# Strided convolution, two attention layers and top-one mixture of experts

A Trainium2 kernel in raw Bass, and a series of changes to it. Each change is traced through the code, then its result is given.

For each of 16 images the kernel computes a 7x7 stride-3 convolution, two attention layers with layer norms, and a top-one expert layer. `every_image` runs one body per engine, and the convolution, first layer norm and first projections of image `i + 1` are worked into the body of image `i`. The tensor engine writes convolution sums, scores, projections and pieces into the PSUM tensors `T`, `M`, `O` and `CV`; ACT and the DVE empty them, DMAs copy bf16 parts of the queries and keys into `stack`, and Pool fills constant rows and scales the attention outputs. The buffer `big` holds `stack` during attention and `tok`, `hid`, `mask` and `sel` during the expert layer. Engines are ordered by counting semaphores whose thresholds are linear in the image index.

## The inputs

The reference program's inputs, by name, type and shape:

~~~text
x: float32 [16, 128, 60, 108]
L0_tok_W: float32 [128, 6272]
L0_tok_b: float32 [128]
L0_attn_qkv_w: float32 [384, 128]
L0_attn_qkv_b: float32 [384]
L0_attn_out_w: float32 [128, 128]
L0_attn_out_b: float32 [128]
L0_ffn_ln1_g: float32 [128]
L0_ffn_ln1_b: float32 [128]
L0_ffn_Wq: float32 [128, 128]
L0_ffn_bq: float32 [128]
L0_ffn_Wk: float32 [128, 128]
L0_ffn_bk: float32 [128]
L0_ffn_Wv: float32 [128, 128]
L0_ffn_bv: float32 [128]
L0_ffn_Wo: float32 [128, 128]
L0_ffn_bo: float32 [128]
L0_ffn_gate_W: float32 [128, 8]
L0_ffn_gate_b: float32 [8]
L0_ffn_W1: float32 [8, 128, 512]
L0_ffn_b1: float32 [8, 512]
L0_ffn_W2: float32 [8, 512, 128]
L0_ffn_b2: float32 [8, 128]
~~~

## The kernel

This version passes the check below. Parts that the changes do not touch are left out, as marked.

~~~python
from contextlib import ExitStack
import numpy as np
import concourse.bass as bass
from concourse import mybir
F32 = mybir.dt.float32
F32R = mybir.dt.float32r
BF16 = mybir.dt.bfloat16
U16 = mybir.dt.uint16
ALU = mybir.AluOpType
ACT = mybir.ActivationFunctionType
AX = mybir.AxisListType
B, C, HI, WI = 16, 128, 60, 108
KH, STRIDE, PAD = 7, 3, 3
HO, WO = (HI + 2 * PAD - KH) // STRIDE + 1, (WI + 2 * PAD - KH) // STRIDE + 1
TAPS = KH * KH
L = HO * WO
HL = L // 2
H, HD = 8, C // 8
KB = 120
NB = L // KB
GH = 4
NG = H // GH
ATT = 2
STEPS = 2 * NB
GROWS = GH * NB
TILES = 2 * GROWS
ONES_FROM = (0, 2, 6)
ONES = 2 * len(ONES_FROM)
AHEAD = 8
PER_STEP = 5
ROWS1_STEP = 10
PAIRS = ATT * NG * STEPS * 2
NP = 4
OUTS = ATT * NG * 2
E, FF = 8, 4 * C
FB = FF // C
EPS = 1e-5
SCALE = 1.0 / float(HD) ** 0.5
HROWS = HO // 2
XROWS = 37
XCOLS = (WI + 2 * PAD) // STRIDE
ROW0 = (0, 27)
BASE = (0, PAD)
CHUNKS = (((0, 11), (11, 10), (21, 10)), ((27, 11), (38, 11), (49, 11)))
CH = 3
CPI = 2 * CH
RAW_ROWS = 11
BIG_TAPS = 40
TERMS = ((0, 0), (0, 1), (1, 0), (1, 1), (0, 2), (2, 0))
SROWS = HD * len(TERMS)
MAXROW = C - 3
STACK_IN = 16 * len(TERMS)
def slot_uses():
# ... lines 54 to 64 left out
    for e in range(E):
        for f in range(FB):
# ... lines 67 to 69 left out
            if f == 2 and e + 1 < E:
                u += [f"mask{e + 1}"]
    return u + ["gw", "b2"]
T_INDEX = {name: n for n, name in enumerate(slot_uses())}
assert len(T_INDEX) % 2 == 0
T_PER = len(T_INDEX) // 2
def slot(use):
    return T_INDEX[use] % 2
def filled(i, use):
    return i * T_PER + (T_INDEX[use] // 2 + 1)
def before(i, use):
    return i * T_PER + T_INDEX[use] // 2
def pair_no(a, g, s, pair):
    return ((a * NG + g) * STEPS + s) * 2 + pair
LOADS = {
    "mean_w": [C, C], "ident": [C, C], "cos": [C, L], "sin": [C, L], "key": [KB, NB, E], "ones8": [E, C],
    "vecs": [C, 12], "b1": [C, E * FB], "q0": [C, C], "qp0": [C, C], "k0": [C, C], "kp0": [C, C], "v0": [C, C],
    "q1": [C, C], "k1": [C, C], "v1": [C, C], "bv0": [KB, C], "bv1": [KB, C],
    "o0": [C, NG, C], "o1": [C, NG, C], "gate_w": [C, E], "gate_b": [KB, NB, E],
    "w1": [C, E * FF], "w2": [C, E * FB, C], "b2": [E, C],
}
VEC = {n: k for k, n in enumerate(
    ["conv_b", "q0", "qp0", "k0", "kp0", "q1", "k1", "o0", "o1", "ln_g", "ln_b", "eps"])}
FILL = ({"split": 9, "tiles": 24, "rows0": 7, "rows1": TAPS},
        {"mean": 3, "var": 4, "split": 14, "tiles": 13, "rows0": 7, "rows1": TAPS})
PIECES = [(name, hf) for z in "qk" for hf in range(2) for name in (f"{z}0", f"{z}p0")] + [("v0", 0), ("v0", 1)]
EARLY = 2
HIGH_AT, MIDDLE_AT = 11, 15
def build(nc, x, w_conv, sel_rows, consts, out):
    with ExitStack() as ctx:
        def sb(name, shape, dt=F32):
            return ctx.enter_context(nc.sbuf_tensor(name, shape, dt))
        def psum(name, shape):
            return ctx.enter_context(nc.psum_tensor(name, shape, F32))
        def sem(name):
            return ctx.enter_context(nc.semaphore(name))
        T = [psum(f"T{s}", [128, 2, 512]) for s in range(2)]
        M = psum("M", [128, 2, 512])
        O = psum("O", [128, 512])
        CV = psum("CV", [128, 512])
        def halves(ap):
            return ap.rearrange("p (a b) -> p a b", a=2)
        def tv(use):
            return T[slot(use)][:, :, 0:HL]
        wch, wcl = sb("wch", [C, TAPS, C], F32R), sb("wcl", [C, TAPS, C], F32R)
        K = {name: sb(name, shape) for name, shape in LOADS.items()}
        selb = sb("selb", [E, E, C], BF16)
        def vec(name):
            return K["vecs"][:, VEC[name]:VEC[name] + 1]
# ... lines 119 to 123 left out
        qk = sb("qk", [C, 2, L])
        parts = sb("parts", [C, 6, L], BF16)
        V = sb("V", [KB, NB, H, 32])
        rm2, rm = sb("rm2", [KB, GROWS, 2]), sb("rm", [KB, NG * GROWS])
        rmt, rmp = sb("rmt", [GROWS, KB]), sb("rmp", [GROWS, 3, KB], BF16)
        gt, gs = sb("gt", [KB, 6, NB, E]), sb("gs", [KB, 4, NB])
        onehotT, weightT = sb("onehotT", [E, L], BF16), sb("weightT", [E, L])
        P = [parts[:, 2 * n:2 * n + 2, :].rearrange("p a b -> p (a b)").bitcast(F32)[0:KB, :].rearrange(
            "p (j q) -> p j q", j=2) for n in range(3)] + [sq[0:KB, :].rearrange("p (j q) -> p j q", j=2)]
        xc0, sq0, nx0 = (parts[:, 2 * n:2 * n + 2, :].rearrange("p a b -> p (a b)").bitcast(F32) for n in range(3))
        big = sb("big", [128, H * 2 * L], BF16)
        stack = big[:, :].rearrange("p (s h n) -> p s h n", h=H, s=2)
        bigf = big[:, :].bitcast(F32)
        tok = bigf[:, 0:L]
        hid = [bigf[:, (1 + n) * L:(2 + n) * L] for n in range(3)]
        sel = bigf[:, 7 * L:8 * L]
        mask = [big[:, (10 + n) * L:(11 + n) * L] for n in range(2)]
        o_sb, sums = xc[:, 0:HL], xc[:, HL:L]
        on = [qk[:, g, :] for g in range(NG)]
        conv_w_loaded, consts_loaded = sem("conv_w_loaded"), sem("consts_loaded")
        weights_split, cleared = sem("weights_split"), sem("cleared")
        t_full, t_read = [sem(f"t_full{s}") for s in range(2)], [sem(f"t_read{s}") for s in range(2)]
        m_full, m_read = [sem(f"m_full{s}") for s in range(2)], [sem(f"m_read{s}") for s in range(2)]
        o_read = sem("o_read")
        conv_full, conv_read = sem("conv_full"), sem("conv_read")
        raw_in = [sem(f"raw_in{n}") for n in range(2)]
        x_high, x_split = sem("x_high"), sem("x_split")
        sq_ready, log_ready, rstd_ready, n_ready = sem("sq_ready"), sem("log_ready"), sem("rstd_ready"), sem("n_ready")
        stats_full, stats_read = sem("stats_full"), sem("stats_read")
        sq0_ready, rstd0_ready, n0_ready = sem("sq0_ready"), sem("rstd0_ready"), sem("n0_ready")
        piece_full, piece_read = sem("piece_full"), sem("piece_read")
        rope_ready = sem("rope_ready")
        high_ready, rest_ready, mid_ready, low_ready = (sem(f"{n}_ready") for n in ("high", "rest", "mid", "low"))
        ones_ready = sem("ones_ready")
        stacked = [sem(f"stacked{h}") for h in range(H)]
        rowmax_ready, rowmax_part, rowmax_in = sem("rowmax_ready"), sem("rowmax_part"), sem("rowmax_in")
        pv_done = sem("pv_done")
        sums_ready, inverse_ready, on_ready = sem("sums_ready"), sem("inverse_ready"), sem("on_ready")
        tok_ready = sem("tok_ready")
        gate_full, gate_read = sem("gate_full"), sem("gate_read")
        gate_step, gate_exp = sem("gate_step"), sem("gate_exp")
        down_done, acc_read = sem("down_done"), sem("acc_read")
        y_ready, stored = sem("y_ready"), sem("stored")
        held = {nc.vector.engine: sem("held_vector"), nc.gpsimd.engine: sem("held_gpsimd")}
        ALL_CONSTS = 16 * (len(LOADS) + 1)
        def hold(eng):
            eng.sem_inc(held[eng.engine], 1)
        def first(m):
            return isinstance(m, int) and m == 0
        def every_image(eng, body):
            body(0, True, True)
            with eng.Fori(1, B - 2) as i:
                body(i, True, True)
            body(B - 2, True, False)
            body(B - 1, False, False)
        block = ctx.enter_context(nc.Block())
        @block.sync
        def _(sp):
            def load_rows(m, half, chunks=range(CH)):
                for c in chunks:
                    row0, rows = CHUNKS[half][c]
                    n, b = CH * half + c, (CH * half + c) % 2
                    if not (isinstance(m, int) and CPI * m + n < 2):
                        sp.wait_ge(x_split, m * CPI + (n - 1))
                    sp.dma_start(raw[b][:, 0:rows, :], x[m, :, row0:row0 + rows, :]).then_inc(raw_in[b], 16)
            load_rows(0, 0)
            sp.dma_start(bigf[:, 0:BIG_TAPS * C].rearrange("p (t n) -> p t n", n=C),
                         w_conv[:, 0:BIG_TAPS, :]).then_inc(conv_w_loaded, 16)
            sp.dma_start(qk[:, :, :].rearrange("p a b -> p (a b)")[:, 0:(TAPS - BIG_TAPS) * C].rearrange(
                "p (t n) -> p t n", n=C), w_conv[:, BIG_TAPS:TAPS, :]).then_inc(conv_w_loaded, 16)
            for name in LOADS:
                sp.dma_start(K[name][:], consts[name]).then_inc(consts_loaded, 16)
            sp.dma_start(parts[:, :, :].rearrange("p a b -> p (a b)").bitcast(F32)[0:E, 0:E * C],
                         sel_rows).then_inc(consts_loaded, 16)
            load_rows(0, 1)
            load_rows(1, 0)
            def stack_heads(i, a):
                sp.wait_ge(low_ready, i * 2 * ATT + (2 * a + 2))
                for h in range(H):
                    if a == 0 and h == H - 2:
                        sp.wait_ge(stored, i * 16)
                    for r, (qp, kp) in enumerate(TERMS):
                        sp.dma_start(stack[HD * r:HD * (r + 1), :, h, :],
                                     parts[HD * h:HD * (h + 1), qp:4 + kp:3 + kp - qp, :]).then_inc(stacked[h], 16)
            def body(i, next_conv, load_ahead):
                if next_conv:
                    load_rows(i + 1, 1, range(CH - 1))
                sp.wait_ge(y_ready, i)
                stack_heads(i, 0)
                if next_conv:
                    load_rows(i + 1, 1, [CH - 1])
                if load_ahead:
                    load_rows(i + 2, 0, range(CH - 1))
                stack_heads(i, 1)
                if load_ahead:
                    load_rows(i + 2, 0, [CH - 1])
                sp.wait_ge(y_ready, i + 1)
                sp.dma_start(out[i], sel).then_inc(stored, 16)
            every_image(sp, body)
            sp.wait_ge(stored, B * 16)
        @block.tensor
        def _(pe):
            def mm(out_ap, lhsT, rhs, start=True, stop=True, **kw):
                return nc.tensor.matmul(out_ap, lhsT, rhs, start=start, stop=stop, skip_group_check=True, **kw)
            def project(i, use, w, src):
                pe.wait_ge(t_read[slot(use)], before(i, use))
                for hf in range(2):
                    last = mm(T[slot(use)][0:w.shape[-1], hf, 0:HL], w, src[:, hf * HL:(hf + 1) * HL])
                last.then_inc(t_full[slot(use)], 1)
            def conv_tap(m, half, tap):
                if tap == 0:
                    pe.wait_ge(x_split, m * CPI + CH * (half + 1))
                    pe.wait_ge(conv_read, m * 2 + half)
                kh, kw = divmod(tap, KH)
                r0 = BASE[half] + kh
                def window(t):
                    return t[:, r0:r0 + STRIDE * (HROWS - 1) + 1:STRIDE, kw % STRIDE, kw // STRIDE:kw // STRIDE + WO]
                acc = CV[:, 0:HL].rearrange("p (r w) -> p r w", w=WO)
                mm(acc, wch[:, tap, :], window(xh), start=(tap == 0), stop=False)
                mm(acc, wcl[:, tap, :], window(xh), start=False, stop=False)
                last = mm(acc, wch[:, tap, :], window(xl), start=False, stop=(tap == TAPS - 1))
                if tap == TAPS - 1:
                    last.then_inc(conv_full, 1)
            taps = []
            def fill(l, place, n=None):
                floor = TAPS if l == 0 else 0
                for _ in range(max(0, min(FILL[l][place] if n is None else n, len(taps) - floor))):
                    conv_tap(*taps.pop(0))
# ... lines 252 to 259 left out
            def values(i):
                use = "v1"
                pe.wait_ge(t_read[slot(use)], before(i, use))
                for b in range(NB):
                    last = mm(T[slot(use)][0:KB, b // 3, (b % 3) * C:(b % 3 + 1) * C],
                              nx[:, b * KB:(b + 1) * KB], K["v1"][:])
                last.then_inc(t_full[slot(use)], 1)
            def first_mean(m):
                pe.wait_ge(conv_read, m * 2 + 2)
                for hf in range(2):
                    if not first(m):
                        pe.wait_ge(m_read[hf], m * ATT * TILES // 2)
                    last = mm(M[:, hf, 0:HL], K["mean_w"][:], hc[:, hf * HL:(hf + 1) * HL])
                last.then_inc(stats_full, 1)
            def first_variance(m):
                pe.wait_ge(sq0_ready, m + 1)
                for hf in range(2):
                    last = mm(M[:, hf, 0:HL], K["mean_w"][:], sq0[:, hf * HL:(hf + 1) * HL])
                last.then_inc(stats_full, 1)
            def piece(m, n):
                name, hf = PIECES[n]
                if n == 0:
                    pe.wait_ge(n0_ready, m + 1)
                    if not first(m):
                        pe.wait_ge(o_read, m * OUTS)
                pe.wait_ge(piece_read, m * len(PIECES) + n)
                if name == "v0":
                    for b in range(3):
                        t = (3 * hf + b) * KB
                        last = mm(O[0:KB, b * C:(b + 1) * C], nx0[:, t:t + KB], K["v0"][:])
                else:
                    last = mm(O[:, 0:HL], K[name][:], nx0[:, hf * HL:(hf + 1) * HL])
                last.then_inc(piece_full, 1)
            def scores_of(i, a, h, qb, hf, dst):
                return mm(dst[0:KB, hf, 0:HL], stack[0:MAXROW, 0, h, qb * KB:(qb + 1) * KB],
                          stack[0:MAXROW, 1, h, hf * HL:(hf + 1) * HL])
            def head_stacked(i, a, h):
                if a == 0 and h in ONES_FROM:
                    pe.wait_ge(ones_ready, i * ONES + 2 * (ONES_FROM.index(h) + 1))
                pe.wait_ge(stacked[h], i * ATT * STACK_IN + (a + 1) * STACK_IN)
            def max_pair(i, a, n):
                h, qb = divmod(n, NB)
# ... lines 302 to 308 left out
            def max_tile(i, a, n):
# ... lines 310 to 312 left out
                if a == 0 and n < 2:
                    pe.wait_ge(acc_read, i * E)
                    pe.wait_ge(stats_read, (i + 1) * 2)
                pe.wait_ge(m_read[hf], (i * ATT + a) * TILES // 2 + n // 2)
                scores_of(i, a, h, qb, hf, M).then_inc(m_full[hf], 1)
            def max_rows(i, a, g):
# ... lines 319 to 323 left out
                else:
                    pe.wait_ge(rowmax_ready, i * ATT + (a + 1))
                nc.tensor.transpose(T[slot(use)][0:GROWS, 0, 0:KB], rm[:, g * GROWS:(g + 1) * GROWS],
                                    K["ident"][0:KB, 0:KB]).then_inc(t_full[slot(use)], 1)
            def scores(i, a, g, s, pair):
                qh, kb = divmod(s, NB)
                if s == 0 and pair == 0:
                    pe.wait_ge(rowmax_in, i * ATT * NG * 48 + (a * NG + g + 1) * 48)
                use = f"s{a}{g}.{s}.{pair}"
                pe.wait_ge(t_read[slot(use)], before(i, use))
# ... lines 334 to 338 left out
            def weighted(i, a, g, s, n0=0, n1=HL):
                qh, kb = divmod(s, NB)
                if kb == 0:
                    pe.wait_ge(o_read, i * OUTS + ((a * NG + g) * 2 + qh))
                    if (a, g, qh) == (0, 0, 0):
                        pe.wait_ge(piece_read, (i + 1) * len(PIECES))
# ... lines 345 to 353 left out
            def attention(i, a, next_conv):
                fill(a, "split")
                for n in range(GROWS):
                    max_pair(i, a, n)
                    t = FILL[a]["tiles"]
                    fill(a, "tiles", (n + 1) * t // GROWS - n * t // GROWS)
                for n in range(2):
                    max_tile(i, a, n)
                max_rows(i, a, 0)
                for n in range(2, AHEAD):
                    fill(a, "rows0", 1)
                    max_tile(i, a, n)
                fill(a, "rows0", FILL[a]["rows0"] - (AHEAD - 2))
                n = AHEAD
                for s in range(STEPS):
                    for part in range(PER_STEP):
                        if part < 2:
                            scores(i, a, 0, s, part)
                        elif part == 2 and (s - 1) % NB == 0:
                            weighted(i, a, 0, s - 1)
                        elif part < 4 and s and (s - 1) % NB:
                            weighted(i, a, 0, s - 1, *((0, HL // 2), (HL // 2, HL))[part - 2])
                        if n < TILES:
                            max_tile(i, a, n)
                            n += 1
                    if s == ROWS1_STEP:
                        max_rows(i, a, 1)
                weighted(i, a, 0, STEPS - 1)
                fill(a, "rows1")
                for s in range(STEPS):
                    for pair in range(2):
                        scores(i, a, 1, s, pair)
                    if s:
                        weighted(i, a, 1, s - 1)
                weighted(i, a, 1, STEPS - 1)
                if a == 1 and next_conv:
                    first_mean(i + 1)
                use = f"out{a}"
                pe.wait_ge(t_read[slot(use)], before(i, use))
                pe.wait_ge(on_ready, i * OUTS + (a + 1) * NG * 2)
                for hf in range(2):
                    for g in range(NG):
                        last = mm(T[slot(use)][:, hf, 0:HL], K[f"o{a}"][:, g, :], on[g][:, hf * HL:(hf + 1) * HL],
                                  start=(g == 0), stop=(g == NG - 1))
                last.then_inc(t_full[slot(use)], 1)
            def down(i, n):
                e, f = divmod(n, FB)
                if f == 0:
                    pe.wait_ge(acc_read, i * E + e)
                    if e == 0:
                        pe.wait_ge(gate_read, i + 1)
                use = f"h{e}.{f}"
                pe.wait_ge(t_read[slot(use)], filled(i, use))
                for hf in range(2):
                    last = mm(M[:, hf, 0:HL], K["w2"][:, n, :], hid[n % 3][:, hf * HL:(hf + 1) * HL],
                              start=(f == 0), stop=(f == FB - 1))
                last.then_inc(down_done, 1)
# ... lines 411 to 417 left out
            def experts(i, next_conv):
# ... lines 419 to 421 left out
                for hf in range(2):
                    pe.wait_ge(m_read[hf], (i + 1) * ATT * TILES // 2)
                for b in range(NB):
                    last = mm(M[0:KB, 0, b * E:(b + 1) * E], tok[:, b * KB:(b + 1) * KB], K["gate_w"][:])
# ... lines 426 to 447 left out
            def body(i, next_conv, load_ahead):
                taps[:] = [(i + 1, half, tap) for half in range(2) for tap in range(TAPS)] if next_conv else []
                attention(i, 0, next_conv)
                pe.wait_ge(t_read[slot("out0")], filled(i, "out0"))
                layernorm(i, 1, h1)
                pe.wait_ge(n_ready, i * 2 + 1)
                for use in ("q1", "k1"):
                    project(i, use, K[use][:], nx)
                values(i)
                attention(i, 1, next_conv)
                if next_conv:
                    first_variance(i + 1)
                pe.wait_ge(t_read[slot("out1")], filled(i, "out1"))
                layernorm(i, 2, xc)
                if next_conv:
                    for n in range(EARLY):
                        piece(i + 1, n)
                experts(i, next_conv)
# ... lines 466 to 476 left out
        def _(act):
            def evac_conv(m, half):
                act.wait_ge(conv_full, m * 2 + (half + 1))
                nc.scalar.activation(hc[:, half * HL:(half + 1) * HL], CV[:, 0:HL], ACT.Identity,
                                     bias=vec("conv_b")).then_inc(conv_read, 1)
            def layernorm(i, l):
                act.wait_ge(t_read[slot(f"mean{l}")], filled(i, f"mean{l}"))
                nc.scalar.activation(sq[:], xc[:], ACT.Square).then_inc(sq_ready, 1)
                use = f"var{l}"
# ... lines 486 to 496 left out
            def high(i, a):
                if a == 0:
                    act.wait_ge(rope_ready, i * 2 + 2)
                    act.wait_ge(piece_full, (i + 1) * len(PIECES))
                for z, name in enumerate(("q", "k")):
                    if a == 1:
                        use = f"{name}1"
# ... lines 504 to 506 left out
                        act.wait_ge(t_read[slot(use)], filled(i, use))
                    nc.scalar.activation(parts[:, 3 * z, :], qk[:, z, :], ACT.Copy).then_inc(high_ready, 1)
            def middle(i, a):
                for z in range(2):
                    act.wait_ge(rest_ready, i * 2 * ATT + (2 * a + z + 1))
                    nc.scalar.activation(parts[:, 3 * z + 1, :], qk[:, z, :], ACT.Copy).then_inc(mid_ready, 1)
            def rows(i, a, g):
                use = f"rows{a}{g}"
                act.wait_ge(t_full[slot(use)], filled(i, use))
                nc.scalar.activation(rmt[:], T[slot(use)][0:GROWS, 0, 0:KB], ACT.Copy,
                                     scale=-1.0).then_inc(t_read[slot(use)], 1)
            def rows_in(i, a, g):
                act.wait_ge(ones_ready, (i + 1) * ONES)
                act.wait_ge(rowmax_part, i * 20 + (a * NG + g + 1) * 5)
                for part in range(3):
                    dst = stack[MAXROW + part:MAXROW + part + 1, 0, GH * g:GH * (g + 1), :]
                    act.dma_start(dst.rearrange("p h n -> p (h n)").rearrange("p (c q) -> p c q", q=KB), rmp[:, part, :]).then_inc(rowmax_in, 16)
            def exps(i, a, g, s):
                if g == 0 and s == 0:
                    for h in range(H):
                        act.wait_ge(stacked[h], i * ATT * STACK_IN + (a + 1) * STACK_IN)
                for pair in range(2):
                    n, use = pair_no(a, g, s, pair), f"s{a}{g}.{s}.{pair}"
                    act.wait_ge(pv_done, i * PAIRS + max(n - (NP - 1), 0))
                    act.wait_ge(t_full[slot(use)], filled(i, use))
                    nc.scalar.activation(P[n % NP][:, :, :], T[slot(use)][0:KB, :, 0:HL], ACT.Exp,
                                         scale=SCALE).then_inc(t_read[slot(use)], 1)
            def evac_out(i, k):
                act.wait_ge(pv_done, i * PAIRS + (k + 1) * 2 * NB)
                act.wait_ge(on_ready, i * OUTS + k)
                nc.scalar.activation(o_sb, O[:, 0:HL], ACT.Copy).then_inc(o_read, 1)
            def invert_sums(i, k):
                act.wait_ge(sums_ready, i * OUTS + (k + 1))
                nc.scalar.activation(sums, sums, ACT.Ln).then_inc(log_ready, 1)
                act.wait_ge(log_ready, i * OUTS + (k + 1))
                nc.scalar.activation(sums, sums, ACT.Exp, scale=-1.0).then_inc(inverse_ready, 1)
            def attention(i, a, next_conv):
                for g in range(NG):
                    k = (a * NG + g) * 2
                    if g == 0:
                        rows(i, a, 0)
                    rows_in(i, a, g)
                    for s in range(STEPS):
                        exps(i, a, g, s)
                        if s == 1 and g:
                            invert_sums(i, k - 1)
                        if s == NB:
                            evac_out(i, k)
                        if s == NB + 2:
                            invert_sums(i, k)
                        if g == 0 and s == ROWS1_STEP:
                            rows(i, a, 1)
                        if next_conv and (a, g, s) == (1, 1, 2):
                            evac_conv(i + 1, 1)
                    evac_out(i, k + 1)
                invert_sums(i, k + 1)
            def experts(i, next_conv):
                act.wait_ge(n_ready, i * 2 + 2)
                nc.scalar.activation(tok, nx[:], ACT.Identity, bias=vec("ln_b"), scale=vec("ln_g")).then_inc(tok_ready, 1)
                act.wait_ge(gate_step, i * 8 + 2)
                nc.scalar.activation(gt[:, 2], gt[:, 1], ACT.Exp).then_inc(gate_exp, 1)
                for n in range(E * FB):
# ... lines 569 to 583 left out
                    if f == 2 and e + 1 < E:
                        use = f"mask{e + 1}"
                        act.wait_ge(acc_read, i * E + e)
                        act.wait_ge(t_full[slot(use)], filled(i, use))
                        nc.scalar.activation(halves(mask[(e + 1) % 2]), tv(use), ACT.Copy).then_inc(t_read[slot(use)], 1)
            def body(i, next_conv, load_ahead):
                act.preload_act_table_set("natural_log_exp_and_others")
                attention(i, 0, next_conv)
                act.wait_ge(t_read[slot("out0")], filled(i, "out0"))
                if next_conv:
                    evac_conv(i + 1, 0)
                layernorm(i, 1)
                high(i, 1)
                middle(i, 1)
                attention(i, 1, next_conv)
                if next_conv:
                    first_layernorm(i + 1)
                layernorm(i, 2)
                experts(i, next_conv)
# ... lines 603 to 610 left out
        def _(dve):
            def split_rows(m, half):
                dve.wait_ge(conv_full, m * 2 + half)
                for c in range(CH):
                    row0, rows = CHUNKS[half][c]
                    n = CH * half + c
                    b, r = n % 2, PAD + row0 - ROW0[half]
                    dve.wait_ge(raw_in[b], m * 16 * CH + 16 * (n // 2 + 1))
                    src = raw[b][:, 0:rows, :].rearrange("p r (w s) -> p r s w", s=STRIDE)
                    hi = xh[:, r:r + rows, :, 1:1 + WI // STRIDE]
# ... lines 621 to 624 left out
            def centre(i, l, src):
                use = f"mean{l}"
                dve.wait_ge(t_full[slot(use)], filled(i, use))
                nc.vector.tensor_tensor(halves(xc[:]), halves(src[:]), tv(use), ALU.subtract).then_inc(t_read[slot(use)], 1)
            def normalise(i, l):
                dve.wait_ge(rstd_ready, i * 2 + l)
                nc.vector.tensor_tensor(nx[:], xc[:], sq[:], ALU.mult).then_inc(n_ready, 1)
            def first_centre(m):
                dve.wait_ge(stats_full, m * 2 + 1)
                nc.vector.tensor_tensor(halves(xc0), halves(hc[:]), M[:, :, 0:HL], ALU.subtract).then_inc(stats_read, 1)
            def first_normalise(m):
                dve.wait_ge(rstd0_ready, m + 1)
                nc.vector.tensor_tensor(nx0, xc0, sq0, ALU.mult).then_inc(n0_ready, 1)
            def piece(m, n):
                name, hf = PIECES[n]
                at = slice(hf * HL, (hf + 1) * HL)
                if n == 0:
                    dve.wait_ge(n0_ready, m + 1)
                dve.wait_ge(piece_full, m * len(PIECES) + (n + 1))
                if name == "v0":
                    add_value_bias(0, hf, O[0:KB, 0:3 * C]).then_inc(piece_read, 1)
                    return
                z = "qk".index(name[0])
                if z == 1:
                    dve.wait_ge(rope_ready, m * 2 + 1)
                table, dst = ("sin", sq0) if "p" in name else ("cos", xc0)
                nc.vector.scalar_tensor_tensor(dst[:, at], O[:, 0:HL], vec(name), K[table][:, at],
                                               ALU.add, ALU.mult).then_inc(piece_read, 1)
                if n == 4 * z + 3:
                    dve.wait_ge(piece_read, m * len(PIECES) + (n + 1))
                    nc.vector.tensor_tensor(qk[:, z, :], xc0, sq0, ALU.add).then_inc(rope_ready, 1)
            def add_value_bias(a, bank, src):
                for b in range(3):
                    last = nc.vector.tensor_tensor(
                        V[:, 3 * bank + b, :, 0:HD], src[:, b * C:(b + 1) * C].rearrange("p (h d) -> p h d", d=HD),
                        K[f"bv{a}"][:, :].rearrange("p (h d) -> p h d", d=HD), ALU.add)
                return last
            def rest(i, a, z):
                n = i * 2 * ATT + (2 * a + z + 1)
                dve.wait_ge(high_ready, n)
                nc.vector.tensor_tensor(qk[:, z, :], qk[:, z, :], parts[:, 3 * z, :], ALU.subtract).then_inc(rest_ready, 1)
            def low(i, a, z):
                n = i * 2 * ATT + (2 * a + z + 1)
                dve.wait_ge(mid_ready, n)
                nc.vector.tensor_tensor(parts[:, 3 * z + 2, :], qk[:, z, :], parts[:, 3 * z + 1, :],
                                        ALU.subtract).then_inc(low_ready, 1)
            def values(i):
                use = "v1"
                dve.wait_ge(t_full[slot(use)], filled(i, use))
                for bank in range(2):
                    last = add_value_bias(1, bank, T[slot(use)][0:KB, bank, 0:3 * C])
                last.then_inc(t_read[slot(use)], 1)
            def reduce_pair(i, a, n):
                use = f"max{a}.{n}"
                dve.wait_ge(t_full[slot(use)], filled(i, use))
                nc.vector.tensor_reduce(rm[:, n:n + 1], T[slot(use)][0:KB, :, 0:HL], AX.XY,
                                        ALU.max).then_inc(t_read[slot(use)], 1)
            def reduce_tile(i, a, n):
                hf = n % 2
                dve.wait_ge(m_full[hf], (i * ATT + a) * TILES // 2 + (n // 2 + 1))
                nc.vector.tensor_reduce(rm2[:, n // 2, hf:hf + 1], M[0:KB, hf, 0:HL], AX.X, ALU.max).then_inc(m_read[hf], 1)
            def join_halves(i, a):
                for hf in range(2):
                    dve.wait_ge(m_read[hf], (i * ATT + (a + 1)) * TILES // 2)
                nc.vector.tensor_reduce(rm[:, GROWS:2 * GROWS], rm2[:], AX.X, ALU.max).then_inc(rowmax_ready, 1)
            def row_max_parts(i, a, g):
                use = f"rows{a}{g}"
                step = i * 20 + (a * NG + g) * 5
                dve.wait_ge(t_read[slot(use)], filled(i, use))
                for part in range(3):
                    nc.vector.tensor_copy(rmp[:, part, :], rmt[:]).then_inc(rowmax_part, 1)
                    if part < 2:
                        dve.wait_ge(rowmax_part, step + (2 * part + 1))
                        nc.vector.tensor_tensor(rmt[:], rmt[:], rmp[:, part, :], ALU.subtract).then_inc(rowmax_part, 1)
                        dve.wait_ge(rowmax_part, step + (2 * part + 2))
            def spread_sums(i, k):
                dve.wait_ge(o_read, i * OUTS + (k + 1))
                hold(dve)
                nc.vector.stream_shuffle(sums, o_sb, [HD + r % HD for r in range(32)]).then_inc(sums_ready, 1)
            def attention(i, a, next_conv):
                k = a * NG * 2
                for n in range(GROWS):
                    reduce_pair(i, a, n)
                for n in range(2):
                    reduce_tile(i, a, n)
                row_max_parts(i, a, 0)
                for n in range(2, AHEAD):
                    reduce_tile(i, a, n)
                n = AHEAD
                for s in range(STEPS):
                    for _ in range(PER_STEP):
                        if n < TILES:
                            reduce_tile(i, a, n)
                            n += 1
                            if n == TILES:
                                join_halves(i, a)
                    if s == NB + 1:
                        spread_sums(i, k)
                row_max_parts(i, a, 1)
                spread_sums(i, k + 1)
                if a == 0 and next_conv:
                    split_rows(i + 1, 1)
                spread_sums(i, k + 2)
                spread_sums(i, k + 3)
            def add_out(i, a, dst, residual):
                use = f"out{a}"
                dve.wait_ge(t_full[slot(use)], filled(i, use))
                nc.vector.scalar_tensor_tensor(halves(dst[:]), tv(use), vec(f"o{a}"), halves(residual[:]),
                                               ALU.add, ALU.add).then_inc(t_read[slot(use)], 1)
                dve.wait_ge(t_read[slot(use)], filled(i, use))
            def gate(i):
                def per_token(ap):
                    return ap.unsqueeze(2).to_broadcast([KB, NB, E])
                base = i * 8
                dve.wait_ge(gate_full, i + 1)
                nc.vector.tensor_tensor(gt[:, 0], M[0:KB, 0, 0:NB * E].rearrange("p (b e) -> p b e", e=E),
                                        K["gate_b"][:], ALU.add).then_inc(gate_read, 1)
                dve.wait_ge(gate_read, i + 1)
                nc.vector.tensor_reduce(gs[:, 0], gt[:, 0], AX.X, ALU.max).then_inc(gate_step, 1)
                dve.wait_ge(gate_step, base + 1)
                nc.vector.tensor_tensor(gt[:, 1], gt[:, 0], per_token(gs[:, 0]), ALU.subtract).then_inc(gate_step, 1)
                dve.wait_ge(gate_step, base + 2)
                nc.vector.scalar_tensor_tensor(gt[:, 3], gt[:, 1], 0.0, K["key"][:], ALU.is_ge, ALU.mult).then_inc(gate_step, 1)
                dve.wait_ge(gate_step, base + 3)
                nc.vector.tensor_reduce(gs[:, 1], gt[:, 3], AX.X, ALU.max).then_inc(gate_step, 1)
                dve.wait_ge(gate_step, base + 4)
                nc.vector.tensor_tensor(gt[:, 4], gt[:, 3], per_token(gs[:, 1]), ALU.is_equal).then_inc(gate_step, 1)
                dve.wait_ge(gate_exp, i + 1)
                nc.vector.tensor_reduce(gs[:, 2], gt[:, 2], AX.X, ALU.add).then_inc(gate_step, 1)
                dve.wait_ge(gate_step, base + 6)
                nc.vector.reciprocal(gs[:, 3], gs[:, 2]).then_inc(gate_step, 1)
                dve.wait_ge(gate_step, base + 7)
                nc.vector.tensor_tensor(gt[:, 5], gt[:, 4], per_token(gs[:, 3]), ALU.mult).then_inc(gate_step, 1)
            def take_expert(i, e):
                dve.wait_ge(down_done, i * E * FB + (e + 1) * FB)
                if e == 0:
                    dve.wait_ge(stored, i * 16)
                    nc.vector.tensor_copy(halves(sel), M[:, :, 0:HL]).then_inc(acc_read, 1)
                else:
# ... lines 764 to 769 left out
            def finish(i):
                dve.wait_ge(acc_read, (i + 1) * E)
                for use, op in (("gw", ALU.mult), ("b2", ALU.add)):
                    dve.wait_ge(t_full[slot(use)], filled(i, use))
                    nc.vector.tensor_tensor(halves(sel), halves(sel), tv(use), op).then_inc(t_read[slot(use)], 1)
                    dve.wait_ge(t_read[slot(use)], filled(i, use))
                nc.vector.tensor_tensor(sel, sel, h1[:], ALU.add).then_inc(y_ready, 1)
            def body(i, next_conv, load_ahead):
                attention(i, 0, next_conv)
                add_out(i, 0, h1, hc)
                centre(i, 1, h1)
                normalise(i, 1)
                rest(i, 1, 0)
                rest(i, 1, 1)
                values(i)
                low(i, 1, 0)
                low(i, 1, 1)
                attention(i, 1, next_conv)
                if next_conv:
                    first_centre(i + 1)
                add_out(i, 1, xc, nx)
                centre(i, 2, xc)
                if next_conv:
                    first_normalise(i + 1)
                    piece(i + 1, 0)
                normalise(i, 2)
                if next_conv:
                    piece(i + 1, 1)
                gate(i)
                for e in range(E):
                    if next_conv:
                        for n in range(EARLY + FB * e, min(EARLY + FB * (e + 1), len(PIECES))):
                            piece(i + 1, n)
                    take_expert(i, e)
                    if next_conv and e == HIGH_AT // FB:
                        for z in range(2):
                            rest(i + 1, 0, z)
                    if next_conv and e == MIDDLE_AT // FB:
                        for z in range(2):
                            low(i + 1, 0, z)
                    if load_ahead and e == MIDDLE_AT // FB + 1:
                        split_rows(i + 2, 0)
                finish(i)
            dve.wait_ge(cleared, 3)
            split_rows(0, 0)
            dve.wait_ge(conv_w_loaded, 32)
            staged = ((slice(0, BIG_TAPS), bigf[:, 0:BIG_TAPS * C]),
                      (slice(BIG_TAPS, TAPS), qk[:, :, :].rearrange("p a b -> p (a b)")[:, 0:(TAPS - BIG_TAPS) * C]))
            for n, (t, src) in enumerate(staged):
                w = src.rearrange("p (t n) -> p t n", n=C)
                nc.vector.tensor_copy(wch[:, t, :], w)
# ... lines 821 to 831 left out
            for n in range(len(PIECES)):
                piece(0, n)
            for z in range(2):
                rest(0, 0, z)
# ... lines 836 to 839 left out
        def _(pool):
            nc.gpsimd.memset(xh[:, :, :, :].bitcast(F32), 0.0).then_inc(cleared, 1)
            nc.gpsimd.memset(xl[:, :, :, :].bitcast(F32), 0.0).then_inc(cleared, 1)
            nc.gpsimd.memset(V[:], 1.0).then_inc(cleared, 1)
            def body(i, next_conv, load_ahead):
                pool.wait_ge(weights_split, 3)
                pool.wait_ge(y_ready, i)
                for n, h0 in enumerate(ONES_FROM):
                    h1 = (ONES_FROM + (H,))[n + 1]
                    if h1 == H:
                        pool.wait_ge(stored, i * 16)
                    hold(pool)
                    nc.gpsimd.memset(stack[SROWS:C, 0, h0:h1, :], 0.0).then_inc(ones_ready, 1)
                    nc.gpsimd.memset(stack[SROWS:C, 1, h0:h1, :], 1.0).then_inc(ones_ready, 1)
                for k in range(OUTS):
                    g, qh = k // 2 % NG, k % 2
                    pool.wait_ge(inverse_ready, i * OUTS + (k + 1))
                    nc.gpsimd.tensor_tensor(on[g][:, qh * HL:(qh + 1) * HL], o_sb, sums, ALU.mult).then_inc(on_ready, 1)
            every_image(pool, body)
def layouts(p):
    n = np.arange(C)
    turned = np.where(n % 8 < 4, n + 4, n - 4)
    sign = np.where(n % 8 < 4, -1.0, 1.0).astype(np.float32)
    freq = (1.0 / np.float32(10000.0) ** (np.arange(0, HD, 2, dtype=np.float32) / np.float32(HD))).astype(np.float32)
    angle = freq[n % 8][:, None] * np.arange(L, dtype=np.float32)[None, :]
    def heads(w):
        r = np.zeros((C, NG, C), np.float32)
        for h in range(H):
            r[32 * (h % GH):32 * (h % GH) + HD, h // GH, :] = w[HD * h:HD * (h + 1), :]
        return r
    def rows(v):
        return np.broadcast_to(v, (KB, C))
# ... lines 872 to 893 left out
def kernel(**inputs):
# ... lines 895 to 901 left out
    ap = {k: nc.dram_tensor(k, v.shape, mybir.dt.from_np(v.dtype), kind="ExternalInput").ap() for k, v in arrays.items()}
    out = nc.dram_tensor("out", (B, C, L), F32, kind="ExternalOutput").ap()
# ... lines 904 to 907 left out
~~~

## The check

Each version is built for the chip and then run in the instruction-level simulator with its race detector on. The run must end, and the outputs must be finite and agree with the reference within bounds. A version can fail by a data race (a PSUM bank conflict among them), a semaphore race, a deadlock, NaN or inf, wrong values, a read of memory that it has not written, or a refusal by the build. The simulator fills memory that was never written with NaN and refuses most reads of bytes that still belong to an earlier tile.

## Change 1, to the kernel above

This one passes the check and is taken as given; a later change starts from it.

~~~diff
--- before.py
+++ after.py
@@ -176,6 +176,14 @@
                 body(i, True, True)
             body(B - 2, True, False)
             body(B - 1, False, False)
+        def stack_heads(eng, i, a, heads):
+            eng.wait_ge(low_ready, i * 2 * ATT + (2 * a + 2))
+            if eng.engine in held:
+                hold(eng)
+            for h in heads:
+                for r, (qp, kp) in enumerate(TERMS):
+                    eng.dma_start(stack[HD * r:HD * (r + 1), :, h, :],
+                                  parts[HD * h:HD * (h + 1), qp:4 + kp:3 + kp - qp, :]).then_inc(stacked[h], 16)
         block = ctx.enter_context(nc.Block())
         @block.sync
         def _(sp):
~~~

## Change 2, on top of change 1

~~~diff
--- before.py
+++ after.py
@@ -24,6 +24,7 @@
 STEPS = 2 * NB
 GROWS = GH * NB
 TILES = 2 * GROWS
+SP_HEADS = 6
 ONES_FROM = (0, 2, 6)
 ONES = 2 * len(ONES_FROM)
 AHEAD = 8
@@ -93,7 +94,7 @@
 FILL = ({"split": 9, "tiles": 24, "rows0": 7, "rows1": TAPS},
         {"mean": 3, "var": 4, "split": 14, "tiles": 13, "rows0": 7, "rows1": TAPS})
 PIECES = [(name, hf) for z in "qk" for hf in range(2) for name in (f"{z}0", f"{z}p0")] + [("v0", 0), ("v0", 1)]
-EARLY = 2
+EARLY = 3
 HIGH_AT, MIDDLE_AT = 11, 15
 def build(nc, x, w_conv, sel_rows, consts, out):
     with ExitStack() as ctx:
@@ -178,8 +179,6 @@
             body(B - 1, False, False)
         def stack_heads(eng, i, a, heads):
             eng.wait_ge(low_ready, i * 2 * ATT + (2 * a + 2))
-            if eng.engine in held:
-                hold(eng)
             for h in heads:
                 for r, (qp, kp) in enumerate(TERMS):
                     eng.dma_start(stack[HD * r:HD * (r + 1), :, h, :],
@@ -205,24 +204,16 @@
                          sel_rows).then_inc(consts_loaded, 16)
             load_rows(0, 1)
             load_rows(1, 0)
-            def stack_heads(i, a):
-                sp.wait_ge(low_ready, i * 2 * ATT + (2 * a + 2))
-                for h in range(H):
-                    if a == 0 and h == H - 2:
-                        sp.wait_ge(stored, i * 16)
-                    for r, (qp, kp) in enumerate(TERMS):
-                        sp.dma_start(stack[HD * r:HD * (r + 1), :, h, :],
-                                     parts[HD * h:HD * (h + 1), qp:4 + kp:3 + kp - qp, :]).then_inc(stacked[h], 16)
             def body(i, next_conv, load_ahead):
                 if next_conv:
                     load_rows(i + 1, 1, range(CH - 1))
                 sp.wait_ge(y_ready, i)
-                stack_heads(i, 0)
+                stack_heads(sp, i, 0, range(SP_HEADS))
                 if next_conv:
                     load_rows(i + 1, 1, [CH - 1])
                 if load_ahead:
                     load_rows(i + 2, 0, range(CH - 1))
-                stack_heads(i, 1)
+                stack_heads(sp, i, 1, range(SP_HEADS))
                 if load_ahead:
                     load_rows(i + 2, 0, [CH - 1])
                 sp.wait_ge(y_ready, i + 1)
@@ -525,10 +516,11 @@
                                      scale=-1.0).then_inc(t_read[slot(use)], 1)
             def rows_in(i, a, g):
                 act.wait_ge(ones_ready, (i + 1) * ONES)
-                act.wait_ge(rowmax_part, i * 20 + (a * NG + g + 1) * 5)
                 for part in range(3):
+                    act.wait_ge(rowmax_part, i * 20 + (a * NG + g) * 5 + (2 * part + 1))
                     dst = stack[MAXROW + part:MAXROW + part + 1, 0, GH * g:GH * (g + 1), :]
-                    act.dma_start(dst.rearrange("p h n -> p (h n)").rearrange("p (c q) -> p c q", q=KB), rmp[:, part, :]).then_inc(rowmax_in, 16)
+                    act.dma_start(dst.rearrange("p h n -> p (h n)").rearrange("p (c q) -> p c q", q=KB),
+                                  rmp[:, part, :]).then_inc(rowmax_in, 16)
             def exps(i, a, g, s):
                 if g == 0 and s == 0:
                     for h in range(H):
@@ -802,7 +794,8 @@
                     piece(i + 1, 0)
                 normalise(i, 2)
                 if next_conv:
-                    piece(i + 1, 1)
+                    for n in range(1, EARLY):
+                        piece(i + 1, n)
                 gate(i)
                 for e in range(E):
                     if next_conv:
@@ -859,7 +852,10 @@
                     hold(pool)
                     nc.gpsimd.memset(stack[SROWS:C, 0, h0:h1, :], 0.0).then_inc(ones_ready, 1)
                     nc.gpsimd.memset(stack[SROWS:C, 1, h0:h1, :], 1.0).then_inc(ones_ready, 1)
+                stack_heads(pool, i, 0, range(SP_HEADS, H))
                 for k in range(OUTS):
+                    if k == OUTS // 2:
+                        stack_heads(pool, i, 1, range(SP_HEADS, H))
                     g, qh = k // 2 % NG, k % 2
                     pool.wait_ge(inverse_ready, i * OUTS + (k + 1))
                     nc.gpsimd.tensor_tensor(on[g][:, qh * HL:(qh + 1) * HL], o_sb, sums, ALU.mult).then_inc(on_ready, 1)
~~~

The change moves the `stack` DMAs of heads 6 and 7 from SP to Pool without `hold`, makes `rows_in` wait per part, and raises `EARLY` to 3 with a matching DVE loop. Two things are to be checked: whether Pool's DMAs into `stack` start only after `low_ready` and `stored` permit them, and whether each `rowmax_part` threshold implies that its slice of `rmp` is written.

Pool's `body` runs its memsets first, and the last group stands behind `pool.wait_ge(stored, i * 16)`; `stack_heads(pool, i, 0, range(SP_HEADS, H))` follows. The key half of heads 6 and 7 is bf16 columns 14L to 16L of `big`, which is `sel`, so that wait protects the previous store. SP keeps heads 0 to 5, outside `sel`. `low` raises `low_ready` twice per attention, giving the thresholds `4i + 2` and `4i + 4`. The Trainium skill ("DMA: Bandwidth & Descriptors") states that the issuing sequencer waits before it dispatches a DMA. The second call stands at `k` = 4, before attention 1's first product. Each head still gets six DMAs of 16, the 96 of `STACK_IN`.

In `row_max_parts` the copies into `rmp` are increments 1, 3 and 5 of a group's five, with a DVE wait after each of the first four. `2 * part + 1` gives 1, 3 and 5, so each DMA reads a finished slice; the subtractions write only `rmt`.

With `EARLY` = 3 the DVE takes pieces 0, 1, 2, then 3 to 6, then 7 to 9, all ten.

Verdict: it passes the check.

Result: the version passed the check.

## Change 3, to the kernel above

~~~diff
--- before.py
+++ after.py
@@ -93,7 +93,7 @@
 FILL = ({"split": 9, "tiles": 24, "rows0": 7, "rows1": TAPS},
         {"mean": 3, "var": 4, "split": 14, "tiles": 13, "rows0": 7, "rows1": TAPS})
 PIECES = [(name, hf) for z in "qk" for hf in range(2) for name in (f"{z}0", f"{z}p0")] + [("v0", 0), ("v0", 1)]
-EARLY = 2
+EARLY = 3
 HIGH_AT, MIDDLE_AT = 11, 15
 def build(nc, x, w_conv, sel_rows, consts, out):
     with ExitStack() as ctx:
~~~

The change raises the constant `EARLY` from 2 to 3 and edits no other line. Two things are to be checked: whether the DVE calls `piece(i + 1, n)` exactly once, in order, for every `n` in `PIECES`, and whether the waits on `piece_full` and `piece_read` between the tensor engine and the DVE can all be met.

`PIECES` has 4 + 4 + 2 = 10 entries. For image `i + 1` the DVE's `body` calls `piece(i + 1, 0)`, then `piece(i + 1, 1)`, and then the loop `range(EARLY + FB * e, ...)`. With `EARLY` = 3 and `FB` = 4 that loop gives 3 to 6 at `e` = 0 and 7 to 9 at `e` = 1. Index 2 is therefore missing from the DVE's sequence, while the tensor engine's `for n in range(EARLY)` issues 0, 1 and 2.

The prologue handles all ten pieces of image 0, which leaves both counters at 10. For image 1 the DVE reads pieces 0 and 1, so `piece_read` is 12. The tensor engine's piece 2 waits for exactly 12, runs, and raises `piece_full` to 13. After `gate(0)` the DVE enters piece 3 and waits for `piece_full` at 10 + 4 = 14. The fourteenth increment belongs to the tensor engine's piece 3, which first waits for `piece_read` at 10 + 3 = 13. The thirteenth increment of `piece_read` is attached to the DVE instruction that is waiting. Each engine waits for the other, and neither can advance.

Verdict: it deadlocks.

Result: the version deadlocked.

~~~text
DeadlockException: Deadlock detected!
simulate(): machine quiescent with 22 timeline(s) still parked — deadlock:
  Core 0: PE waits for DVE, DVE waits for PE.
  The program has branches, so an instruction said to be still to come may never run.
  Core 0: PE is stuck at I-2373 (Matmult, kernel.py:227): piece_read (Sem129) is 12 and must be >= 13. DVE I-11050 (TensorScalarPtr, kernel.py:651) would add 1, but DVE is stuck at it; 24 more instructions would add to it.
  Core 0: DVE is stuck at I-11050 (TensorScalar
~~~

## Change 4, to the kernel above

~~~diff
--- before.py
+++ after.py
@@ -24,6 +24,7 @@
 STEPS = 2 * NB
 GROWS = GH * NB
 TILES = 2 * GROWS
+SP_HEADS = 6
 ONES_FROM = (0, 2, 6)
 ONES = 2 * len(ONES_FROM)
 AHEAD = 8
@@ -93,7 +94,7 @@
 FILL = ({"split": 9, "tiles": 24, "rows0": 7, "rows1": TAPS},
         {"mean": 3, "var": 4, "split": 14, "tiles": 13, "rows0": 7, "rows1": TAPS})
 PIECES = [(name, hf) for z in "qk" for hf in range(2) for name in (f"{z}0", f"{z}p0")] + [("v0", 0), ("v0", 1)]
-EARLY = 2
+EARLY = 3
 HIGH_AT, MIDDLE_AT = 11, 15
 def build(nc, x, w_conv, sel_rows, consts, out):
     with ExitStack() as ctx:
@@ -517,10 +518,11 @@
                                      scale=-1.0).then_inc(t_read[slot(use)], 1)
             def rows_in(i, a, g):
                 act.wait_ge(ones_ready, (i + 1) * ONES)
-                act.wait_ge(rowmax_part, i * 20 + (a * NG + g + 1) * 5)
                 for part in range(3):
+                    act.wait_ge(rowmax_part, i * 20 + (a * NG + g) * 5 + (2 * part + 1))
                     dst = stack[MAXROW + part:MAXROW + part + 1, 0, GH * g:GH * (g + 1), :]
-                    act.dma_start(dst.rearrange("p h n -> p (h n)").rearrange("p (c q) -> p c q", q=KB), rmp[:, part, :]).then_inc(rowmax_in, 16)
+                    act.dma_start(dst.rearrange("p h n -> p (h n)").rearrange("p (c q) -> p c q", q=KB),
+                                  rmp[:, part, :]).then_inc(rowmax_in, 16)
             def exps(i, a, g, s):
                 if g == 0 and s == 0:
                     for h in range(H):
@@ -794,7 +796,8 @@
                     piece(i + 1, 0)
                 normalise(i, 2)
                 if next_conv:
-                    piece(i + 1, 1)
+                    for n in range(1, EARLY):
+                        piece(i + 1, n)
                 gate(i)
                 for e in range(E):
                     if next_conv:
~~~

The change defines `SP_HEADS`, raises `EARLY` to 3 with a DVE loop over pieces 1 to `EARLY - 1`, and makes `rows_in` wait on `rowmax_part` separately for each part. Two things are to be checked: whether each `rowmax_part` threshold implies that `rmp[:, part, :]` is written, and whether the tensor engine and the DVE handle every `piece` in one consistent order.

`row_max_parts` starts a group at `step = i * 20 + (a * NG + g) * 5` and raises `rowmax_part` five times: copy, subtract, copy, subtract, copy. The DVE waits for each of the first four before going on, so the copies into `rmp` for parts 0, 1 and 2 are `step` plus 1, 3 and 5. The new threshold adds `2 * part + 1`, the same 1, 3 and 5. A DMA of one slice may overlap the copy of the next, but the bytes differ, and the subtractions write only `rmt`. The slices are rewritten for group 1 only after `rows(i, a, 1)`, which follows `exps` of step 10; those scores began after `rowmax_in` had counted the group's three DMAs, 48.

The tensor engine's loop issues pieces 0, 1 and 2. The DVE takes 0, then `range(1, EARLY)` gives 1 and 2, then `e` = 0 gives 3 to 6 and `e` = 1 gives 7 to 9: ten in ascending order. A tensor-engine piece waits for `piece_read` at `10m + n`, the DVE's for `piece_full` at `10m + n + 1`, so the two alternate on `O`.

`SP_HEADS` is only a constant here.

Verdict: it passes the check.

Result: the version passed the check.

## Change 5, on top of change 2

~~~diff
--- before.py
+++ after.py
@@ -179,6 +179,8 @@
             body(B - 1, False, False)
         def stack_heads(eng, i, a, heads):
             eng.wait_ge(low_ready, i * 2 * ATT + (2 * a + 2))
+            if eng.engine in held:
+                hold(eng)
             for h in heads:
                 for r, (qp, kp) in enumerate(TERMS):
                     eng.dma_start(stack[HD * r:HD * (r + 1), :, h, :],
@@ -516,11 +518,10 @@
                                      scale=-1.0).then_inc(t_read[slot(use)], 1)
             def rows_in(i, a, g):
                 act.wait_ge(ones_ready, (i + 1) * ONES)
+                act.wait_ge(rowmax_part, i * 20 + (a * NG + g + 1) * 5)
                 for part in range(3):
-                    act.wait_ge(rowmax_part, i * 20 + (a * NG + g) * 5 + (2 * part + 1))
                     dst = stack[MAXROW + part:MAXROW + part + 1, 0, GH * g:GH * (g + 1), :]
-                    act.dma_start(dst.rearrange("p h n -> p (h n)").rearrange("p (c q) -> p c q", q=KB),
-                                  rmp[:, part, :]).then_inc(rowmax_in, 16)
+                    act.dma_start(dst.rearrange("p h n -> p (h n)").rearrange("p (c q) -> p c q", q=KB), rmp[:, part, :]).then_inc(rowmax_in, 16)
             def exps(i, a, g, s):
                 if g == 0 and s == 0:
                     for h in range(H):
~~~

The change makes `stack_heads` call `hold(eng)` on Pool after the `low_ready` wait, and replaces the per-part waits in `rows_in` with one wait before the loop. Two things are to be checked: whether the single `rowmax_part` threshold covers all three slices of `rmp` for its group, and whether Pool's DMAs read `parts` only after `low_ready` reaches its target.

`row_max_parts` raises `rowmax_part` five times per group, and the three copies into `rmp` are increments 1, 3 and 5, with a DVE wait after each of the first four. Four groups make the 20 per image. The single threshold `i * 20 + (a * NG + g + 1) * 5` equals the group's start plus 5, reached when the copy of part 2 completes; the copies of parts 0 and 1 ended before it. All three DMAs therefore read written slices. They add 3 × 16 = 48 to `rowmax_in`, the step by which `scores` waits.

Pool executes `eng.wait_ge(low_ready, i * 2 * ATT + (2 * a + 2))`, then one `sem_inc` on `held_gpsimd`, then the DMAs of heads 6 and 7. The targets are `4i + 2` and `4i + 4`, and each pair of increments comes from `low` for `z` = 0 and 1. `low` itself waits for `mid_ready`, which follows `rest_ready` and `high_ready`, so all six slices of `parts` are written. The increment touches a separate semaphore and leaves the wait in front of the DMAs. Each of those heads still counts 96 on `stacked[h]`.

Verdict: it passes the check.

Result: the version passed the check.
